# A change to a kernel

A Trainium2 kernel in raw Bass. Each change is traced through the code before it is run; then its result is given, and at the end why.

## The inputs

From the reference program:

~~~python
kernel_name = 'mk_conv_attn_hybrid_d2_conv_nchw128_340f67'
~~~

The reference program's inputs, by name, type and shape:

~~~text
x: float32 [8, 128, 64, 64]
L0_conv_W_in: float32 [128, 512]
L0_conv_conv_w: float32 [256, 2]
L0_conv_conv_b: float32 [256]
L0_conv_W_x: float32 [256, 40]
L0_conv_W_dt: float32 [8, 256]
L0_conv_b_dt: float32 [256]
L0_conv_A_log: float32 [256, 16]
L0_conv_D: float32 [256]
L0_conv_W_out: float32 [256, 128]
L0_conv_gn_gamma: float32 [128]
L0_conv_gn_beta: float32 [128]
L1_attn_W1: float32 [256, 16]
L1_attn_b1: float32 [16]
L1_attn_w2: float32 [16, 1]
L1_attn_b2: float32 [1]
L1_ffn_gate_w: float32 [64, 128]
L1_ffn_gate_b: float32 [64]
L1_ffn_weight1: float32 [64, 129, 512]
L1_ffn_weight2: float32 [64, 513, 128]
~~~

## The kernel

This version passes the check below. Parts that the changes do not touch are left out, as marked.

~~~python
from contextlib import ExitStack
import concourse.bass as bass
from concourse import mybir
ALU = mybir.AluOpType
ACT = mybir.ActivationFunctionType
AX = mybir.AxisListType
F32 = mybir.dt.float32
C = 128
L = 4096
DI = 256
NS = 16
T = 1024
NCH = L // T
SUP = 2048
NA = 16
NE = 64
# ... lines 17 to 20 left out
NDX = 6
NG32 = DI // 8
# ... lines 23 to 27 left out
class Sem:
    def __init__(self, handle):
        self.h, self.n, self.at = handle, 0, {}
    def tick(self, key, step=1):
# ... lines 32 to 37 stand in the diff
    def wait_ge(self, sem, key):
        value = sem.at[key] if key in sem.at or self.e is not COUNTING else 1
        if self.passed.get(sem, 0) < value:
            self.e.wait_ge(sem.h, value)
            self.passed[sem] = value
# ... lines 43 to 46 left out
    tensor_tensor = tensor_scalar = scalar_tensor_tensor = tensor_tensor_scan = tensor_copy = op
    tensor_reduce = bn_stats = bn_aggr = reciprocal = max = match_replace = memset = affine_select = op
COUNTING = Counting()
# ... lines 50 to 56 stand in the diff
            ("SP", "xl xo go bo xr do eo B C rt rx v0 mvo nl to xs fs fl xn el t1o xto lgo gl Gx bias W")):
        for _op in _ops.split():
            ENGINE[_op] = _engine
    TOOK = {"x2": 0.7, "z2": 0.62, "d3": 1.1, "l1": 4.7, "q": 1.16, "t2a": 0.65, "G1a": 3.8, "avv": 0.72, "dnv": 0.75,
# ... lines 61 to 63 left out
            "e3v": 1.65, "e4a": 0.72, "e4v": 0.77, "G0": 4.6, "G1": 2.5, "G1b": 4.4, "G1c": 4.4, "G1d": 4.7,
            "G3v": 0.72, "G4": 0.5, "x1": 2.1, "z1": 1.05, "d1": 2.1, "d2": 1.05, "y": 2.1, "mo": 2.1, "g2": 0.3,
# ... lines 66 to 71 stand in the diff
    RANK = {"S": 0, "ex": 0, "F": 0, "avv": 0, "dnv": 0, "q": 1, "av": 1, "dn": 1, "y": 2, "T": 5, "T4": 5,
            "rt": 0, "rx": 0, "B": 0, "C": 0, "e0": 1, "e0v": 1, "e1": 1, "e1v": 1, "x3": 2, "z3": 2, "d1v": 2,
            "d2v": 2, "d2n": 2, "d4": 2, "k1": 2}
    LAND, STORE, LOAD, SEM = 9.5, 3.0, 4.0, 0.15
    def __init__(self, NB):
        self.NB = NB
        self.order, self.bank, self.uses = [], {}, [0] * 8
        self.misc, self.closer, self.sums = [5, 6, 7], {}, 0
        self.slot, self.slot_before, self.users, self.ring = {}, {}, [None] * NTH, 0
        self.half, self.half_before = [None, None], {}
        self.ex_before, self.ex_user = {}, [None, None]
        self.e_before, self.last_e = {}, [None, None, None]
        self.xn_use, self.xn_last = {}, []
        self.needs, self.ends, self.clock = {}, {}, dict.fromkeys(("ACT", "DVE", "PE", "SP"), 0.0)
        self.bank4 = None
        names = ["T", "F", "S", "ex", "av", "avv", "convl", "x1", "conv", "gate", "low", "soft", "out", "rt", "rx", "BC", "q",
                 "scan", "y", "v", "vl", "norm", "nl", "pro0", "pro1", "fl", "xn", "el", "ea", "eb", "side", "gl", "Gx", "W"]
        self.streams = {n: [] for n in names}
        for b in range(NB):
            for g in range(NCH):
                self.project(b, g)
            self.scan(b)
            self.norm(b)
        for b in range(NB):
            for I in (1, 0):
                self.attention(b, I)
                self.epilogue(b, I)
        for a in range(NB // 2):
            self.gate(a)
        self.add("W", "bias", after=[("e1v", NB - 1, 0, 3)])
        for gi in range(NW):
            self.add("W", "W", gi, after=[("Gx", NB // 2 - 1, 0), ("dn", NB - 1, 0, 7)])
        self.run()
        self.tail()
    def add(self, stream, op, *k, after=()):
        st = (op, *k)
        assert st not in self.needs, st
        self.needs[st] = [x if isinstance(x[1], (int, float)) and isinstance(x[0], tuple) else (x, self.SEM)
# ... lines 110 to 115 stand in the diff
        add, last = self.add, 2 * g + 1
        n = NCH * NG32
        gone, normed = [], b - 2 if b >= 2 and g == 0 else 0 if b == 1 and g == 1 else -1
        if normed >= 0:
            gone = [(op, normed, kk) for kk in T0_ORDER[6:] for op in ("p4g", "p4f")] + [
# ... lines 121 to 126 left out
        for s in (2 * g, 2 * g + 1):
# ... lines 128 to 148 left out
            add("low", "d1", b, s, after=[("x3", b, s, 1)])
            add("low", "d1v", b, s, after=[("d1", b, s)] + (
                [("d2", *prev, 1), (("bo", *prev), self.STORE)] if has else []))
            two = (b, s - 2) if s > 1 else (b - 1, s + 6)
# ... lines 153 to 163 stand in the diff
        add("soft", "k1", b, last, after=[("l1", b, g)])
        add("soft", "do", b, last, after=[("k1", b, last)])
        add("soft", "eo", b, last, after=[("k1", b, last)])
# ... lines 167 to 174 left out
        add, n = self.add, NCH * NG32
# ... lines 176 to 216 left out
        add, NB = self.add, self.NB
# ... lines 218 to 251 left out
        add = self.add
# ... lines 253 to 281 left out
        add, m2 = self.add, jb % 2
# ... lines 283 to 292 left out
        pair, before = jb // 2, (b - 1, 0) if I else (b, 1)
        lo = max(0, (jb - 1) * 128 - I * SUP)
        wait = 1.4 if (jb - 1) * 128 >= I * SUP else 0.2
# ... lines 296 to 307 left out
        add, n = self.add, 8 * (I + 1) - 1
# ... lines 309 to 331 left out
        add = lambda *x, **k: self.add("side", *x, **k)
# ... lines 333 to 350 left out
        self.bank[key] = (i, self.uses[i])
        self.uses[i] += 1
    def bank_for(self, st):
# ... lines 354 to 357 left out
        found = [self.emptied(i) for i in self.misc]
        found = [f for f in found if f]
        return min(found, key=lambda f: f[1]) if found else None
    def emptied(self, i):
# ... lines 362 to 365 left out
    def run(self):
        heads = {n: 0 for n in self.streams}
        left = sum(len(x) for x in self.streams.values())
        while left:
            found = {}
            for name, todo in self.streams.items():
                if heads[name] == len(todo):
                    continue
                st = todo[heads[name]]
                at = 0.0
                for dep, late in self.needs[st]:
                    if dep not in self.ends:
                        break
                    at = max(at, self.ends[dep] + late)
                else:
                    if st[0] in self.EMPTIES or st[0] == "y":
                        bank = self.bank_for(st)
# ... lines 383 to 389 stand in the diff
            engine = min(start, key=lambda e: start[e])
            able = [f for f in found[engine] if f[0] <= start[engine] + 0.01]
            _, _, name, st = min(able, key=lambda f: (f[1], f[0]))
# ... lines 393 to 396 left out
    def put(self, st, start):
# ... lines 398 to 401 left out
        if op in self.EMPTIES:
            i, _ = self.bank_for(st)
# ... lines 404 to 414 left out
    def took(self, op, *k):
        if op in ("T", "T4", "F", "S", "ex"):
            _, I, jb = k[:3]
            w = SUP - max(0, jb * 128 - I * SUP)
            return {"T": 0.19 + 0.000833 * w, "T4": 0.2 + 0.00333 * w, "F": 0.84 + 0.0021 * w, "S": 0.1 + 0.00205 * w,
                    "ex": 0.22 + 0.000833 * w}[op]
# ... lines 421 to 426 stand in the diff
    def slots(self, key, w):
        if w > 1024:
# ... lines 429 to 440 left out
    def tail(self):
        NB = self.NB
# ... lines 443 to 467 left out
def hybrid_kernel(nc, NB, x, W_in, conv_w, conv_b, W_x, W_dt, b_dt, A_log, D, W_out, gn_gamma, gn_beta,
                  W1, b1, w2, b2, gate_w, gate_b, we1, we2, out):
    ctx = ExitStack()
    with ctx:
        def sb(name, shape, dt=F32):
            return ctx.enter_context(nc.sbuf_tensor(name, shape, dt))
        TR = ctx.enter_context(nc.psum_tensor("banks", [128, 8, 512], F32))
        def dram(name, shape):
            return nc.dram_tensor(name, shape, F32, kind="Internal").ap()
# ... lines 477 to 484 left out
        ident = sb("ident", [128, 128])
# ... lines 486 to 489 left out
        Wx = sb("Wx", [128, 2, 40])
        Wdt = sb("Wdt", [128, DI])
        Wo = sb("Wo", [128, 4, C])
        sel = sb("sel", [128, 4, 32])
        W1f = sb("W1f", [128, 8, NA])
        W1g = sb("W1g", [128, 8, NA])
        w2b = sb("w2b", [128, 4, 32])
        gw = sb("gw", [128, NE])
        gmask = sb("gmask", [128, 4])
        rmask = sb("rmask", [128, 8])
        cb = sb("cb", [128, 2])
        cbh = sb("cbh", [128, 2])
        bdt = sb("bdt", [128, 2])
        Dv = sb("Dv", [128, 4])
        An = sb("An", [128, NG32])
        gam = sb("gam", [128, 2])
        b1r = sb("b1r", [128, 1])
        w2r = sb("w2r", [128, 1])
# ... lines 508 to 513 stand in the diff
            a = top[0]
            top[0] += n
            assert top[0] <= ARENA, top[0]
# ... lines 517 to 520 left out
        DXR = [cut(T) for _ in range(NDX)]
# ... lines 522 to 526 left out
        BC = cut(512)
        shared = top[0]
        TZ, XC = halves(cut(T)), halves(cut(T))
        EV, MV2 = cut(2 * T), cut(2 * T)
        E8, MB = ([halves(v[:, T * e:T * e + T]) for e in range(2)] for v in (EV, MV2))
# ... lines 532 to 538 left out
        TH = [cut(SUP) for _ in range(NTH)]
# ... lines 540 to 544 left out
        EPa = [cut(512) for _ in range(2)]
        EPb, EPd = cut(512), cut(512)
        ST = cut(NG32)
# ... lines 548 to 556 left out
        wxl = TH[3][:, 0:2 * 40].rearrange("p (k n) -> p k n", k=2)
        w1l = TH[4][:, 0:2 * NA].rearrange("p (k n) -> p k n", k=2)
        al = TH[5][:, 0:NG32]
# ... lines 560 to 566 left out
        PT = arena[:, 18432:18432 + NE * NB].rearrange("p (e b) -> p e b", b=NB)
# ... lines 568 to 580 left out
        plan = Plan(NB)
        ORDER, BANK = plan.order, plan.bank
# ... lines 583 to 591 stand in the diff
            S(n) for n in ("pad_ve", "x_in", "xc_out", "gt_out", "bc_out", "xr_in"))
        dt_out, dx_out, b_in, mo_out, mo_in, t0x_in, t0_out, xn_out, f_out, xn_in, t0l_in, t1_out = (
            several(n) for n in ("dt_out", "dx_out", "b_in", "mo_out", "mo_in", "t0x_in", "t0_out", "xn_out", "f_out",
                                 "xn_in", "t0l_in", "t1_out"))
        dt_in, dx_in, f_in = several("dt_in", NDT), several("dx_in", NDX), several("f_in", 8)
        c_in, yg_in, x2_out, lg_out = (S(n) for n in ("c_in", "yg_in", "x2_out", "lg_out"))
        tanh, score, exped, masked, filled_th = (S(n) for n in ("tanh", "score", "exped", "masked", "th_filled"))
        xth, zth, soft_ac, ln_ac, decay, t0_ac = (S(n) for n in ("xth", "zth", "soft_ac", "ln_ac", "decay", "t0_ac"))
# ... lines 600 to 605 stand in the diff
            S("lgl_in"), [S("xt_in0"), S("xt_in1")], S("top_ve"), S("gexp_ac"))
        bias_in, w_in, gelu_ac, oe_ve = (
            S("bias_in"), [S(f"w_in{i}") for i in range(NW)], S("gelu_ac"), S("oe_ve"))
# ... lines 609 to 627 left out
        def group(w):
            u, gg = w // 8, PERM[w % 8]
            return w // NG32, 8 * (u % 4) + gg, gg
        def dt_slot(b, w):
            return (b * NCH * NG32 + w) % NDT
        def dx_slot(b, w):
            return (b * NCH * NG32 + w) % NDX
# ... lines 635 to 645 left out
        def written(q_, *key):
            i, u = BANK[key]
            q_.wait_ge(filled[i], u + 1)
        def evacuated(q_, *key):
            i, u = BANK[key]
            q_.wait_ge(emptied[i], u + 1)
        def piece_before(b, t, back):
            return (b, t - back) if t >= back else (b - 1, t - back + 8)
        def shared_left(q_, b):
            if b + 1 < NB:
                s = 2 * plan.early(b + 1) - 1
                for x in (s - 1, s):
                    q_.wait_ge(dt_out[x % 2], (b + 1, x))
                    q_.wait_ge(dx_out[x % 2], (b + 1, x))
# ... lines 660 to 668 left out
        def tensor(e):
            q_ = Waits(e)
            def opened(key):
                i, u = BANK[key]
# ... lines 673 to 683 stand in the diff
                    t = e.transpose(TR[:, i, 128 * j:128 * j + 128], src[j], ident[:, :])
                t.then_inc(f.h, f.tick(u))
            for op, *k in ORDER:
# ... lines 687 to 695 left out
                elif op == "z1":
                    b, t, h = k
                    i, f, u = opened((op, *k))
# ... lines 699 to 704 stand in the diff
                    e.matmul(TR[0:40, i, :], Wx[:, 0, :], XC[:, 0, :], start=True, stop=False)
                    e.matmul(TR[0:40, i, :], Wx[:, 1, :], XC[:, 1, :], start=False, stop=True).then_inc(f.h, f.tick(u))
                elif op == "d2":
                    b, t, h = k
                    evacuated(q_, "d1", b, t)
                    i, f, u = opened((op, *k))
                    e.matmul(TR[:, i, :], Wdt[32:40, h * 128:h * 128 + 128], BC[32:40, :], start=True,
# ... lines 712 to 717 stand in the diff
                        for w in (2 * p, 2 * p + 1):
                            _, _, gg = group(w)
# ... lines 720 to 863 left out
                elif op in ("H", "O"):
# ... lines 865 to 881 left out
                    if go >= 0:
# ... lines 883 to 894 left out
                        e.transpose(TR[:, i, 0:128], OR, ident[:, :]).then_inc(f.h, f.tick(u))
# ... lines 896 to 901 left out
                elif op == "oe":
# ... lines 903 to 905 left out
                    e.transpose(TR[:, i, 0:128], acc[:, 2 * a * NE:2 * a * NE + 2 * NE],
                                ident[:, :]).then_inc(f.h, f.tick(u))
                elif op == "fo":
# ... lines 909 to 911 left out
                    for c in range(8):
                        i, f, u = opened(("fo", b, c))
                        e.matmul(TR[:, i, :], OE[lo:lo + NE, 128 * (b // 2):128 * (b // 2) + 128],
                                 MTs[b // 2][lo:lo + NE, chunk(c)], start=True, stop=True).then_inc(f.h, f.tick(u))
        def vector(e):
            q_ = Waits(e)
            def full(key):
# ... lines 919 to 952 stand in the diff
                    v = e.bn_stats(B4[n][:, j, :], TR[:, i, 128 * j:128 * j + 128])
                v.then_inc(bn_ve.h, bn_ve.tick((*key, "s")))
# ... lines 955 to 958 left out
            def normed(key, n, dst):
# ... lines 960 to 964 left out
                v.then_inc(emptied[i].h, emptied[i].tick(u + 1))
            for op, *k in ORDER:
                if op == "x0":
                    b = k[0]
                    if b:
                        written(q_, "z1", b - 1, 7, 1)
                    e.memset(XS[:, 0:1], 0.0).then_inc(pad_ve.h, pad_ve.tick(b))
# ... lines 972 to 980 stand in the diff
                elif op == "z3":
                    b, t, h = k
                    i, f, u = full(("z1", *k))
# ... lines 984 to 989 stand in the diff
                    if t or b:
                        q_.wait_ge(bc_out, piece_before(b, t, 1))
                    e.tensor_copy(BC[0:40, :], TR[0:40, i, :]).then_inc(f.h, f.tick(u))
                elif op == "d2v":
                    b, t, h = k
                    i, f, u = full(("d2", *k))
                    if t > 1 or b:
                        q_.wait_ge(dt_out[t % 2], piece_before(b, t, 2))
# ... lines 998 to 1001 left out
                elif op == "d2n":
                    b, t = k
                    s = t % 2
                    if t > 1 or b:
                        q_.wait_ge(dx_out[s], piece_before(b, t, 2))
                    for h in range(2):
                        evacuated(q_, "d2", *k, h)
                    e.tensor_scalar(MB[s], E8[s], 0.0, None, ALU.max).then_inc(soft_ve.h, soft_ve.tick((*k, "max")))
                    q_.wait_ge(soft_ve, (*k, "max"))
                    e.scalar_tensor_tensor(out=E8[s], in0=MB[s], scalar=-2.0, in1=E8[s], op0=ALU.mult,
                                           op1=ALU.add).then_inc(soft_ve.h, soft_ve.tick((*k, "neg")))
# ... lines 1013 to 1023 stand in the diff
                elif op == "k1":
                    b, t = k
                    s = t % 2
                    q_.wait_ge(ln_ac, (b, t // 2))
                    e.tensor_tensor(E8[s], E8[s], MB[s], ALU.add).then_inc(dt_ve.h, dt_ve.tick((*k, "dt")))
# ... lines 1029 to 1031 left out
                    e.tensor_tensor(MB[s], XC if s else TZ, E8[s], ALU.mult).then_inc(dt_ve.h, dt_ve.tick(tuple(k)))
                elif op == "u":
                    b, w = k
                    c, _, _ = group(w)
# ... lines 1036 to 1038 left out
                    e.tensor_tensor(DXR[x], DXR[x], BR[c % 2], ALU.mult).then_inc(u_ve.h, u_ve.tick(tuple(k)))
                elif op == "h":
                    b, w = k
                    c, g, _ = group(w)
                    x = dx_slot(b, w)
# ... lines 1044 to 1050 stand in the diff
                    b, w = k
                    _, g, _ = group(w)
                    q_.wait_ge(scan_ve, tuple(k))
                    e.tensor_copy(ST[:, g:g + 1], DXR[dx_slot(b, w)][:, T - 1:T]).then_inc(st_ve.h,
                                                                                         st_ve.tick(tuple(k)))
                elif op == "c":
                    b, w = k
                    c, _, _ = group(w)
# ... lines 1059 to 1065 stand in the diff
                    b, n = k
                    i, f, u = full(("y", *k))
                    kb = n % 4
                    q_.wait_ge(yg_in, (*k, "gate"))
                    e.scalar_tensor_tensor(out=YZ[kb], in0=YZ[kb], scalar=Dv[:, kb:kb + 1], in1=TR[:, i, :],
                                           op0=ALU.mult, op1=ALU.add).then_inc(f.h, f.tick(u))
                    q_.wait_ge(f, u)
                    e.tensor_tensor(YZ[kb], YZ[kb], GT, ALU.mult).then_inc(gate_ve.h, gate_ve.tick(tuple(k)))
# ... lines 1074 to 1335 left out
                elif op == "fo":
# ... lines 1337 to 1339 left out
                    for c in range(8):
                        i, f, u = full(("fo", b, c))
                        e.tensor_tensor(t_[:, chunk(c)], t_[:, chunk(c)], TR[:, i, :],
# ... lines 1343 to 1351 stand in the diff
                    if t % 2 == 0 and h == 0:
                        norm_left(q_, b, t // 2)
                    if t or b:
                        before = piece_before(b, t, 1)
                        written(q_, "d1", *before)
                        q_.wait_ge(xc_out, before)
# ... lines 1358 to 1365 stand in the diff
                        q_.wait_ge(soft_ve, (b, t - 1))
                    elif t or b:
                        q_.wait_ge(dt_ve, piece_before(b, t, 2))
                    written(q_, "z1", *k)
                    e.activation(TZ[:, h, :], TR[:, BANK[("z1", *k)][0], :], ACT.Tanh,
# ... lines 1371 to 1378 stand in the diff
                    e.activation(EV, EV, ACT.Ln, bias=1.0).then_inc(ln_ac.h, ln_ac.tick((b, g)))
                elif op == "q":
# ... lines 1381 to 1386 stand in the diff
                elif op == "t2a":
                    b, n = k
# ... lines 1389 to 1392 left out
                    e.activation(TT[s], M[s], ACT.Tanh, scale=0.5).then_inc(t0_ac.h, t0_ac.tick((b, n)))
                elif op == "T":
# ... lines 1395 to 1404 left out
                    e.activation(TH[plan.slot[key][q]][:, lo:SUP], Fq[:, I * SUP + lo:I * SUP + SUP], ACT.Tanh,
                                 bias=gcol(b, jb, 4 * q + m)).then_inc(tanh.h, tanh.tick(tuple(k)))
                elif op == "T4":
                    b, I, jb, m = k
                    cs, _ = cols(b, I, jb)
# ... lines 1410 to 1412 left out
                    e.activation(t4[:, :, 0:w], t4[:, :, 0:w], ACT.Tanh).then_inc(tanh.h, tanh.tick((*k, 0)))
                elif op == "ex":
# ... lines 1415 to 1421 left out
                    e.activation(EX[jb % 2][:, cs:SUP], S4[:, cs - sh:SUP - sh], ACT.Exp,
                                 bias=b2r[:, 0:1]).then_inc(exped.h, exped.tick(tuple(k)))
                elif op == "G1a":
                    a = k[0]
                    q_.wait_ge(top_ve, (a, "neg"))
                    e.activation(MTs[a], LG, ACT.Exp, bias=T8[:, 9:10],
                                 accum_out=T8[:, 10:11]).then_inc(gexp_ac.h, gexp_ac.tick(a))
                elif op == "H":
                    gi = k[0]
                    i, u = BANK[("ht", gi)]
                    q_.wait_ge(emptied[i], u + 1)
# ... lines 1433 to 1436 left out
        def gpsimd(e):
            q_ = Waits(e)
            def step(ins, name):
                ins.then_inc(po_const.h, po_const.tick(name))
                q_.wait_ge(po_const, name)
            step(e.memset(ident[:, :], 0.0), 0)
            step(e.affine_select(out=ident[:, :], in_=ident[:, :], compare_op=ALU.not_equal, fill=1.0, base=0,
                                 pattern=[[-1, 128]], channel_multiplier=1), 1)
            e.memset(gmask[:], 1.0 / 32)
# ... lines 1446 to 1451 stand in the diff
            step(e.affine_select(out=gmask[:, :], in_=gmask[:, :], compare_op=ALU.is_ge, fill=0.0, base=31,
                                 pattern=[[32, 4]], channel_multiplier=-1), 8)
            step(e.affine_select(out=pick[:, :], in_=pick[:, :], compare_op=ALU.is_equal, fill=0.0, base=-96,
# ... lines 1455 to 1459 left out
            for op, *k in ORDER:
# ... lines 1461 to 1472 left out
                elif op == "ex":
                    b, I, jb = k
                    cs, diag = cols(b, I, jb)
                    if diag:
                        q_.wait_ge(exped, tuple(k))
                        e.affine_select(out=EX[jb % 2][:, cs:cs + 128], in_=EX[jb % 2][:, cs:cs + 128],
                                        compare_op=ALU.is_gt, fill=0.0, base=0, pattern=[[1, 128]],
# ... lines 1480 to 1490 stand in the diff
                (gam[:, 0:1], gn_gamma.rearrange("(p a) -> p a", a=1)),
# ... lines 1492 to 1504 stand in the diff
                    if t or b:
                        written(q_, "z1", *piece_before(b, t, 1), 1)
# ... lines 1507 to 1512 stand in the diff
                    e.dma_start(rows3(xcd[k[0]], k[1]), XC).then_inc(xc_out.h, xc_out.tick(tuple(k), 16))
                elif op == "go":
                    for h in range(2):
                        evacuated(q_, "z1", *k, h)
                    e.dma_start(rows3(gtd[k[0]], k[1]), TZ).then_inc(gt_out.h, gt_out.tick(tuple(k), 16))
                elif op == "bo":
                    evacuated(q_, "d1", *k)
                    e.dma_start(bcd[k[0]][:, chunk(k[1])], BC[0:2 * NS, :]).then_inc(bc_out.h,
                                                                                   bc_out.tick(tuple(k), 16))
                elif op == "xr":
                    b, g = k
                    q_.wait_ge(xc_out, (b, 2 * g))
                    q_.wait_ge(soft_ve, (b, 2 * g + 1))
                    e.dma_start(TZ, rows3(xcd[b], 2 * g)).then_inc(xr_in.h, xr_in.tick((b, g), 16))
                elif op == "do":
                    b, t = k
                    q_.wait_ge(dt_ve, (b, t, "dt"))
                    e.dma_start(rows3(dtd[b], t), E8[t % 2]).then_inc(dt_out[t % 2].h,
                                                                     dt_out[t % 2].tick((b, t), 16))
                elif op == "eo":
                    b, t = k
                    q_.wait_ge(dt_ve, (b, t))
                    e.dma_start(rows3(dxd[b], t), MB[t % 2]).then_inc(dx_out[t % 2].h,
                                                                     dx_out[t % 2].tick((b, t), 16))
                elif op == "B":
                    b, c = k
                    q_.wait_ge(bc_out, (b, 2 * c + 1))
# ... lines 1540 to 1542 left out
                    e.dma_start(BR[c % 2], bcd[b][0:NS, T * c:T * c + T].unsqueeze(1).to_broadcast(
                        [NS, 8, T])).then_inc(b_in[c % 2].h, b_in[c % 2].tick((b, c), 16))
# ... lines 1545 to 1735 left out
        ctx.enter_context(nc.allow_non_contiguous_dma(reason="small constants, strided rows"))
# ... lines 1737 to 1746 left out
def kernel(**inputs):
# ... lines 1748 to 1753 left out
    for name in _INS:
        a = _np.ascontiguousarray(inputs[name])
        arrays[f"in_{name}_dram"] = a
        args.append(nc.dram_tensor(f"in_{name}_dram", a.shape, _mybir.dt.from_np(a.dtype), kind="ExternalInput").ap())
# ... lines 1758 to 1762 left out
~~~

## The check

Each version is built for the chip and then run in the instruction-level simulator with its race detector on. The run must end, and the outputs must be finite and agree with the reference within bounds. A version can fail by a data race, a semaphore race, a deadlock, NaN or inf, wrong values, a read of memory that it has not written, or a refusal by the build. The simulator fills memory that was never written with NaN and refuses most reads of bytes that still belong to an earlier tile. The race detector takes semaphore waits and drains, with what follows from them, as order. Queue order serves between TensorE's matmuls and transposes, except in the row-tile case below; on another engine it does not order a compute instruction's write after an earlier compute instruction's read, whatever the distance. It also counts as data races, when nothing orders them, two engines on one PSUM bank and 32-partition quadrant, reads included; two matmuls from different row tiles of one tiling mode into one bank and quadrant; and two Pool instructions in which different Q7 cores both read or both write the same 16 partitions, the cores being counted from each operand's start partition. A wait on an engine's compute instruction covers its earlier compute instructions. Most reads of SBUF or PSUM bytes last written under another tensor's name are refused, padding included.

## Change 1, to the kernel above

~~~diff
--- before.py
+++ after.py
@@ -32,6 +32,17 @@
         self.n += step
         assert self.at.setdefault(key, self.n) == self.n, key
         return step
+class Each(dict):
+    def __missing__(self, key):
+        return key
+    def __contains__(self, key):
+        return True
+class Uses(Sem):
+    def __init__(self, handle):
+        super().__init__(handle)
+        self.at = Each()
+    def tick(self, key, step=1):
+        return step
 class Waits:
     def __init__(self, e):
         self.e, self.passed = e, {}
@@ -50,7 +61,7 @@
 class Plan:
     ENGINE = {}
     for _engine, _ops in (
-            ("ACT", "T T4 ex x2 z2 d3 l1 q t2a G1a"),
+            ("ACT", "T T4 ex x2 z2 d3 d4a l1 q t2a G1a"),
             ("DVE", "F avv dnv x0 x3 z3 d1v d2v d2n d4 k1 u h c k v1 mov g1 g2v t1 t2 p1v p2v p3v p4g p4f e0v "
                     "e1v e2v e3v e4a e4v G0 G1 G1b G1c G1d G3v G4"),
             ("PE", "S av dn x1 z1 d1 d2 y mo g2 p1 p2 p3g p3f e0 e1 e2 e3 e4 G2 G3"),
@@ -66,6 +77,7 @@
             "p1": 1.1, "p2": 1.1, "p3g": 1.05, "p3f": 1.05, "e0": 2.5, "e1": 1.1, "e2": 1.1, "e3": 1.1, "e4": 1.05,
             "G2": 1.1, "G3": 2.5, "dn": 2.3, "v0": 2.4, "nl": 1.2, "Gx": 1.2, "bias": 1.2, "W": 1.2}
     ISSUE = 0.6
+    LIGHT = {"x2": 1.4, "x3": 0.75, "d1v": 0.65, "d2v": 1.3, "d4a": 2.3, "d4": 2.2, "k": 0.25}
     EMPTIES = {"x1": "x3", "z1": "z3", "d1": "d1v", "d2": "d2v", "mo": "mov", "g2": "g2v", "p1": "p2v", "p2": "p3v",
                "p3g": "p4g", "p3f": "p4f", "e0": "e0v", "e1": "e1v", "e2": "e3v", "e3": "e4a", "e4": "e4v",
                "G2": "G3v", "G3": "G4"}
@@ -110,6 +122,13 @@
                           for x in after]
         self.streams[stream].append(st)
         return st
+    def light(self, b, s):
+        return b == 0 or b == 1 and s < 2 * self.early(1)
+    def engine(self, st):
+        op, k = st[0], st[1:]
+        if op in ("d1v", "d2v") and self.light(*k[:2]) or op == "k" and k[0] == 0:
+            return "ACT"
+        return self.ENGINE[op]
     def early(self, b):
         return 0 if b == 0 else 1 if b == 1 else NCH
     def project(self, b, g):
@@ -153,11 +172,16 @@
             for h in range(2):
                 add("low", "d2", b, s, h, after=[("d1v", b, s)])
                 add("low", "d2v", b, s, h, after=[("d2", b, s, h)] + (
-                    [(("do", *two), self.STORE)] if two[0] >= 0 else []) + (gone if s % 2 == 0 else []))
-            add("low", "d2n", b, s, after=[("d2v", b, s, 1)] + (
-                [(("eo", *two), self.STORE)] if two[0] >= 0 else []))
-            add("low", "d3", b, s, after=[("d2n", b, s)])
-            add("low", "d4", b, s, after=[("d3", b, s), (("go", b, s), self.STORE)])
+                    [((op, *two), self.STORE) for op in ("do", "eo")] if two[0] >= 0 else []) + (gone if s % 2 == 0 else []))
+            if self.light(b, s):
+                add("low", "d3", b, s, after=[("d2v", b, s, 1)])
+                add("low", "d4a", b, s, after=[("d3", b, s), (("go", b, s), self.STORE)])
+                add("low", "d4", b, s, after=[("d4a", b, s)])
+            else:
+                add("low", "d2n", b, s, after=[("d2v", b, s, 1)] + (
+                    [(("eo", *two), self.STORE)] if two[0] >= 0 else []))
+                add("low", "d3", b, s, after=[("d2n", b, s)])
+                add("low", "d4", b, s, after=[("d3", b, s), (("go", b, s), self.STORE)])
             add("out", "bo", b, s, after=[("d1v", b, s)])
         add("soft", "xr", b, g, after=[("d4", b, last), (("xo", b, last - 1), self.STORE)])
         add("soft", "l1", b, g, after=[("d4", b, last)])
@@ -383,7 +407,7 @@
                         if bank is None:
                             continue
                         at = max(at, bank[1])
-                    found.setdefault(self.ENGINE[st[0]], []).append((at, self.RANK.get(st[0], 3), name, st))
+                    found.setdefault(self.engine(st), []).append((at, self.RANK.get(st[0], 3), name, st))
             assert found, [(todo[heads[n]], [d for d, _ in self.needs[todo[heads[n]]] if d not in self.ends])
                            for n, todo in self.streams.items() if heads[n] < len(todo)]
             start = {e: max(self.clock[e], min(f[0] for f in c)) for e, c in found.items()}
@@ -421,6 +445,8 @@
         if op == "av":
             lo = max(0, 256 * k[2] - k[1] * SUP)
             return 2.1 if lo <= 512 * k[3] else 1.2
+        if op in self.LIGHT and (k[0] == 0 if op == "k" else self.light(*k[:2])):
+            return self.LIGHT[op]
         return self.TOOK.get(op, self.ISSUE)
     def shifted(self, jb, cs):
         return SUP - cs <= 1024 and jb % 2 == 0
@@ -508,6 +534,7 @@
         b2r = sb("b2r", [128, 1])
         gb = sb("gb", [128, 1])
         mhalf = sb("mhalf", [128, 4])
+        neg1 = sb("neg1", [128, 1])
         arena = sb("arena", [128, ARENA])
         top = [0]
         def cut(n):
@@ -583,9 +610,9 @@
         def S(name):
             return Sem(ctx.enter_context(nc.semaphore(name)))
         filled = [S(f"bank{i}_filled") for i in range(8)]
-        emptied = [S(f"bank{i}_emptied") for i in range(8)]
-        const_in, po_const, ve_const, ac_const, pe_const = (
-            S(n) for n in ("const_in", "po_const", "ve_const", "ac_const", "pe_const"))
+        emptied = [Uses(ctx.enter_context(nc.semaphore(f"bank{i}_emptied"))) for i in range(8)]
+        const_in, early_in, po_const, ve_const, ac_const, pe_const = (
+            S(n) for n in ("const_in", "early_in", "po_const", "ve_const", "ac_const", "pe_const"))
         def several(name, n=2):
             return [S(f"{name}{i}") for i in range(n)]
         pad_ve, x_in, xc_out, gt_out, bc_out, xr_in = (
@@ -600,6 +627,7 @@
         tx_ve, soft_ve, dt_ve, u_ve, scan_ve, st_ve, cu_ve, gate_ve, mo_ve, gn_ve, t0_ve, f_ve = (
             S(n) for n in ("tx_ve", "soft_ve", "dt_ve", "u_ve", "scan_ve", "st_ve", "cu_ve", "gate_ve", "mo_ve",
                            "gn_ve", "t0_ve", "f_ve"))
+        st_ac = S("st_ac")
         gn_po, ln_po, y_mm, t0_mm, t1_mm = (S(n) for n in ("gn_po", "ln_po", "y_mm", "t0_mm", "t1_mm"))
         bn_ve, g_ve, rd_ve, t1_ve = (S(n) for n in ("bn_ve", "g_ve", "rd_ve", "t1_ve"))
         lgl_in, xt_in, top_ve, gexp_ac = (
@@ -673,11 +701,7 @@
                 if u:
                     q_.wait_ge(emptied[i], u)
                 return i, filled[i], u + 1
-            q_.wait_ge(const_in, "all")
-            q_.wait_ge(po_const, "all")
             q_.wait_ge(ve_const, "early")
-            e.transpose(TR[:, 7, 0:NE], EPa[0][0:NE, 0:C], ident[0:NE, 0:NE]).then_inc(pe_const.h, pe_const.tick("gw"))
-            q_.wait_ge(ve_const, "all")
             def turn4(key, src):
                 i, f, u = opened(key)
                 for j in range(4):
@@ -699,6 +723,11 @@
                     e.matmul(TR[:, i, :], WinS[:, h * 128:h * 128 + 128], XS[:, 1:513], start=True,
                              stop=True).then_inc(f.h, f.tick(u))
                 elif op == "d1":
+                    if k == [0, 1]:
+                        q_.wait_ge(const_in, "all")
+                        q_.wait_ge(po_const, "all")
+                        e.transpose(TR[:, 4, 0:NE], EPa[0][0:NE, 0:C], ident[0:NE, 0:NE]).then_inc(
+                            pe_const.h, pe_const.tick("gw"))
                     i, f, u = opened((op, *k))
                     for h in range(2):
                         evacuated(q_, "x1", *k, h)
@@ -712,6 +741,7 @@
                              stop=True).then_inc(f.h, f.tick(u))
                 elif op == "y":
                     b, p = k
+                    q_.wait_ge(ve_const, "all")
                     i, f, u = opened(("y", b, p // 4)) if p % 4 == 0 else (5, filled[5], BANK[("y", b, p // 4)][1] + 1)
                     q_.wait_ge(cu_ve, (b, 2 * p + 1))
                     for half in range(2):
@@ -919,34 +949,36 @@
                 i, u = BANK[key]
                 q_.wait_ge(filled[i], u + 1)
                 return i, emptied[i], u + 1
-            q_.wait_ge(const_in, "all")
+            for j in range(4):
+                e.memset(TR[:, 2 * j:2 * j + 2, :], 0.0)
+            q_.wait_ge(early_in, "all")
             e.tensor_copy(WinS[:, :], wil[:, DI:2 * DI])
             cw2 = cwrow.rearrange("p (d k) -> p k d", k=2)
             for j in range(2):
                 e.tensor_tensor(Wc[:, j, :], wil[:, 0:DI], cw2[:, j, :], ALU.mult)
+            e.tensor_scalar(cbh[:, :], cb[:, :], 0.5, None, ALU.mult)
             e.tensor_scalar(Wx[:, :, 0:16], wxl[:, :, 8:24], 0.25, None, ALU.mult)
             e.tensor_scalar(Wx[:, :, 16:32], wxl[:, :, 24:40], 0.5, None, ALU.mult)
-            e.tensor_scalar(Wx[:, :, 32:40], wxl[:, :, 0:8], 0.5, None, ALU.mult)
-            e.tensor_scalar(Dv[:, :], Dv[:, :], 0.5, None, ALU.mult)
-            e.tensor_scalar(Wo[:, :, :], Wo[:, :, :], 0.5, None, ALU.mult)
-            e.memset(sel[:, :, :], 0.0).then_inc(ve_const.h, ve_const.tick("sel"))
-            e.tensor_scalar(cbh[:, :], cb[:, :], 0.5, None, ALU.mult)
-            e.tensor_copy(W1f[:, :, :], w1l[:, 0:1, :].to_broadcast([128, 8, NA]))
-            e.memset(w2b[:, :, :], 0.0).then_inc(ve_const.h, ve_const.tick("w2b"))
-            e.tensor_copy(W1g[:, :, :], w1l[:, 1:2, :].to_broadcast([128, 8, NA]))
-            q_.wait_ge(po_const, "all")
-            q_.wait_ge(ve_const, "w2b")
-            for m in range(4):
-                e.tensor_reduce(sel[:, m, 8 * m:8 * m + 8], ident[:, :].rearrange("p (n c) -> p c n", c=8), AX.X,
-                                ALU.add)
-                e.tensor_scalar(w2b[:, m, 8 * m:8 * m + 8], rmask[:, :], w2r[:, 0:1], None, ALU.mult)
-            for j in range(4):
-                z = e.memset(TR[:, 2 * j:2 * j + 2, :], 0.0)
-            z.then_inc(ve_const.h, ve_const.tick("early"))
-            q_.wait_ge(ac_const, "al")
-            e.tensor_scalar(An[:, :], al, -1.0, None, ALU.mult)
-            q_.wait_ge(pe_const, "gw")
-            e.tensor_copy(gw[:, :], TR[:, 7, 0:NE]).then_inc(ve_const.h, ve_const.tick("all"))
+            e.tensor_scalar(Wx[:, :, 32:40], wxl[:, :, 0:8], 0.5, None, ALU.mult).then_inc(ve_const.h,
+                                                                                          ve_const.tick("early"))
+            def later_constants():
+                q_.wait_ge(const_in, "all")
+                q_.wait_ge(po_const, "all")
+                e.tensor_scalar(Dv[:, :], Dv[:, :], 0.5, None, ALU.mult)
+                e.tensor_scalar(Wo[:, :, :], Wo[:, :, :], 0.5, None, ALU.mult)
+                e.memset(sel[:, :, :], 0.0)
+                e.tensor_copy(W1f[:, :, :], w1l[:, 0:1, :].to_broadcast([128, 8, NA]))
+                e.memset(w2b[:, :, :], 0.0).then_inc(ve_const.h, ve_const.tick("w2b"))
+                e.tensor_copy(W1g[:, :, :], w1l[:, 1:2, :].to_broadcast([128, 8, NA]))
+                q_.wait_ge(ve_const, "w2b")
+                for m in range(4):
+                    e.tensor_reduce(sel[:, m, 8 * m:8 * m + 8], ident[:, :].rearrange("p (n c) -> p c n", c=8), AX.X,
+                                    ALU.add)
+                    e.tensor_scalar(w2b[:, m, 8 * m:8 * m + 8], rmask[:, :], w2r[:, 0:1], None, ALU.mult)
+                q_.wait_ge(ac_const, "al")
+                e.tensor_scalar(An[:, :], al, -1.0, None, ALU.mult)
+                q_.wait_ge(pe_const, "gw")
+                e.tensor_copy(gw[:, :], TR[:, 4, 0:NE]).then_inc(ve_const.h, ve_const.tick("all"))
             def stats(key, n):
                 i, f, u = full(key)
                 for j in range(4):
@@ -972,9 +1004,10 @@
                 elif op == "x3":
                     b, t, h = k
                     q_.wait_ge(xth, tuple(k))
-                    e.tensor_scalar(XC[:, h, :], XC[:, h, :], 1.0, None, ALU.add).then_inc(tx_ve.h,
-                                                                                          tx_ve.tick(tuple(k)))
-                    q_.wait_ge(tx_ve, tuple(k))
+                    if not plan.light(b, t):
+                        e.tensor_scalar(XC[:, h, :], XC[:, h, :], 1.0, None, ALU.add).then_inc(tx_ve.h,
+                                                                                              tx_ve.tick(tuple(k)))
+                        q_.wait_ge(tx_ve, tuple(k))
                     i, f, u = full(("x1", *k))
                     e.scalar_tensor_tensor(out=XC[:, h, :], in0=TR[:, i, :], scalar=cb[:, h:h + 1], in1=XC[:, h, :],
                                            op0=ALU.add, op1=ALU.mult).then_inc(f.h, f.tick(u))
@@ -984,6 +1017,8 @@
                     q_.wait_ge(zth, tuple(k))
                     e.scalar_tensor_tensor(out=TZ[:, h, :], in0=TZ[:, h, :], scalar=1.0, in1=TR[:, i, :],
                                            op0=ALU.add, op1=ALU.mult).then_inc(f.h, f.tick(u))
+                elif op in ("d1v", "d2v", "k") and plan.engine((op, *k)) == "ACT":
+                    pass
                 elif op == "d1v":
                     b, t = k
                     i, f, u = full(("d1", *k))
@@ -1013,11 +1048,16 @@
                 elif op == "d4":
                     b, t = k
                     s = t % 2
+                    if k == [0, 1]:
+                        later_constants()
                     q_.wait_ge(soft_ac, tuple(k))
-                    q_.wait_ge(gt_out, tuple(k))
-                    e.tensor_scalar(TZ, E8[s], 1.0, -1.0, ALU.add, ALU.add).then_inc(soft_ve.h,
-                                                                                    soft_ve.tick((*k, "one")))
-                    q_.wait_ge(soft_ve, (*k, "one"))
+                    if plan.light(b, t):
+                        q_.wait_ge(soft_ac, (*k, "one"))
+                    else:
+                        q_.wait_ge(gt_out, tuple(k))
+                        e.tensor_scalar(TZ, E8[s], 1.0, -1.0, ALU.add, ALU.add).then_inc(soft_ve.h,
+                                                                                        soft_ve.tick((*k, "one")))
+                        q_.wait_ge(soft_ve, (*k, "one"))
                     e.tensor_tensor(TZ, E8[s], TZ, ALU.subtract).then_inc(soft_ve.h, soft_ve.tick((*k, "rest")))
                     q_.wait_ge(soft_ve, (*k, "rest"))
                     e.tensor_tensor(MB[s], MB[s], TZ, ALU.add).then_inc(soft_ve.h, soft_ve.tick(tuple(k)))
@@ -1044,7 +1084,7 @@
                     q_.wait_ge(u_ve, tuple(k))
                     q_.wait_ge(decay, tuple(k))
                     if c:
-                        q_.wait_ge(st_ve, (b, w - NG32))
+                        q_.wait_ge(st_ve if b else st_ac, (b, w - NG32))
                     e.tensor_tensor_scan(DXR[x], DTR[dt_slot(b, w)], DXR[x], ST[:, g:g + 1] if c else 0.0,
                                          ALU.mult, ALU.add).then_inc(scan_ve.h, scan_ve.tick(tuple(k)))
                 elif op == "k":
@@ -1059,7 +1099,7 @@
                     x = dx_slot(b, w)
                     q_.wait_ge(scan_ve, tuple(k))
                     if c < NCH - 1:
-                        q_.wait_ge(st_ve, tuple(k))
+                        q_.wait_ge(st_ve if b else st_ac, tuple(k))
                     q_.wait_ge(c_in, (b, c))
                     e.tensor_tensor(DXR[x], DXR[x], CR, ALU.mult).then_inc(cu_ve.h, cu_ve.tick(tuple(k)))
                 elif op == "v1":
@@ -1343,9 +1383,6 @@
                                         ALU.add).then_inc(f.h, f.tick(u))
         def scalar(e):
             q_ = Waits(e)
-            q_.wait_ge(const_in, "all")
-            e.activation(al, al, ACT.Exp).then_inc(ac_const.h, ac_const.tick("al"))
-            q_.wait_ge(ve_const, "all")
             for op, *k in ORDER:
                 if op == "x2":
                     b, t, h = k
@@ -1358,8 +1395,46 @@
                         if t % 2 == 0:
                             q_.wait_ge(dt_ve, before)
                     written(q_, "x1", *k)
+                    light = plan.light(b, t)
                     e.activation(XC[:, h, :], TR[:, BANK[("x1", *k)][0], :], ACT.Tanh, bias=cbh[:, h:h + 1],
-                                 scale=0.5).then_inc(xth.h, xth.tick(tuple(k)))
+                                 scale=0.5).then_inc(xth.h, xth.tick((*k, "tanh") if light else tuple(k)))
+                    if light:
+                        q_.wait_ge(xth, (*k, "tanh"))
+                        e.activation(XC[:, h, :], XC[:, h, :], ACT.Identity, bias=1.0).then_inc(xth.h,
+                                                                                               xth.tick(tuple(k)))
+                elif op == "d1v" and plan.light(*k):
+                    b, t = k
+                    written(q_, "d1", *k)
+                    if t or b:
+                        q_.wait_ge(bc_out, piece_before(b, t, 1))
+                    i, u = BANK[("d1", *k)]
+                    e.activation(BC[0:40, :], TR[0:40, i, :], ACT.Identity).then_inc(emptied[i].h,
+                                                                                   emptied[i].tick(u + 1))
+                elif op == "d2v" and plan.light(*k[:2]):
+                    b, t, h = k
+                    s = t % 2
+                    written(q_, "d2", *k)
+                    if t > 1 or b:
+                        q_.wait_ge(dt_out[s], piece_before(b, t, 2))
+                        q_.wait_ge(dx_out[s], piece_before(b, t, 2))
+                    i, u = BANK[("d2", *k)]
+                    e.activation(MB[s][:, h, :], TR[:, i, :], ACT.Relu, bias=bdt[:, h:h + 1])
+                    e.activation(E8[s][:, h, :], TR[:, i, :], ACT.Abs, bias=bdt[:, h:h + 1]).then_inc(
+                        emptied[i].h, emptied[i].tick(u + 1))
+                elif op == "d4a":
+                    b, t = k
+                    q_.wait_ge(soft_ac, tuple(k))
+                    q_.wait_ge(gt_out, tuple(k))
+                    q_.wait_ge(po_const, 6)
+                    e.activation(TZ, E8[t % 2], ACT.Identity, bias=1.0).then_inc(soft_ac.h, soft_ac.tick((*k, "add")))
+                    q_.wait_ge(soft_ac, (*k, "add"))
+                    e.activation(TZ, TZ, ACT.Identity, bias=neg1[:, 0:1]).then_inc(soft_ac.h, soft_ac.tick((*k, "one")))
+                elif op == "k" and k[0] == 0:
+                    b, w = k
+                    _, g, _ = group(w)
+                    q_.wait_ge(scan_ve, tuple(k))
+                    e.activation(ST[:, g:g + 1], DXR[dx_slot(b, w)][:, T - 1:T], ACT.Identity).then_inc(
+                        st_ac.h, st_ac.tick(tuple(k)))
                 elif op == "z2":
                     b, t, h = k
                     if t % 2:
@@ -1371,8 +1446,17 @@
                                  scale=0.5).then_inc(zth.h, zth.tick(tuple(k)))
                 elif op == "d3":
                     b, t = k
-                    q_.wait_ge(soft_ve, (*k, "neg"))
-                    e.activation(E8[t % 2], E8[t % 2], ACT.Exp).then_inc(soft_ac.h, soft_ac.tick(tuple(k)))
+                    light = plan.light(b, t)
+                    if k == [0, 0]:
+                        q_.wait_ge(const_in, "all")
+                        e.activation(al, al, ACT.Exp).then_inc(ac_const.h, ac_const.tick("al"))
+                    if light:
+                        for h in range(2):
+                            evacuated(q_, "d2", *k, h)
+                    else:
+                        q_.wait_ge(soft_ve, (*k, "neg"))
+                    e.activation(E8[t % 2], E8[t % 2], ACT.Exp, scale=-1.0 if light else 1.0).then_inc(
+                        soft_ac.h, soft_ac.tick(tuple(k)))
                 elif op == "l1":
                     b, g = k
                     q_.wait_ge(soft_ve, (b, 2 * g + 1))
@@ -1381,6 +1465,7 @@
                     b, w = k
                     _, g, _ = group(w)
                     s = dt_slot(b, w)
+                    q_.wait_ge(ve_const, "all")
                     q_.wait_ge(dt_in[s], (b, w))
                     e.activation(DTR[s], DTR[s], ACT.Exp,
                                  scale=An[:, g:g + 1]).then_inc(decay.h, decay.tick(tuple(k)))
@@ -1446,6 +1531,7 @@
             e.memset(rmask[:], 1.0)
             e.memset(ones[:], 1.0)
             e.memset(pick[:], 1.0)
+            e.memset(neg1[:], -1.0)
             step(e.memset(mhalf[:], -0.5), 6)
             step(e.affine_select(out=gmask[:, :], in_=gmask[:, :], compare_op=ALU.is_ge, fill=0.0, base=0,
                                  pattern=[[-32, 4]], channel_multiplier=1), 7)
@@ -1480,11 +1566,12 @@
                                         channel_multiplier=-1).then_inc(masked.h, masked.tick(tuple(k)))
         def sync(e):
             q_ = Waits(e)
-            loads = [
+            early = [
                 (wil, W_in), (cwrow, conv_w.rearrange("d k -> (d k)").partition_broadcast(128)),
                 (cb[:, :], conv_b.rearrange("(h p) -> p h", p=128)),
                 (wxl, W_x.rearrange("(k p) n -> p k n", p=128)), (Wdt[32:40, :], W_dt),
-                (bdt[:, :], b_dt.rearrange("(h p) -> p h", p=128)),
+                (bdt[:, :], b_dt.rearrange("(h p) -> p h", p=128))]
+            loads = [
                 (Dv[0:64, :], D.rearrange("(k p) -> p k", p=64)), (Dv[64:128, :], D.rearrange("(k p) -> p k", p=64)),
                 (Wo[0:64, :, :], W_out.rearrange("(k p) n -> p k n", p=64)),
                 (Wo[64:128, :, :], W_out.rearrange("(k p) n -> p k n", p=64)),
@@ -1492,13 +1579,13 @@
                 (gam[:, 1:2], gn_beta.rearrange("(p a) -> p a", a=1)),
                 (w1l, W1.rearrange("(k p) n -> p k n", p=128)), (b2r[:, :], b2.partition_broadcast(128)),
                 (EPa[0][0:NE, 0:C], gate_w), (gb[0:NE, :], gate_b.rearrange("(p a) -> p a", a=1)),
-                (gb[NE:2 * NE, :], gate_b.rearrange("(p a) -> p a", a=1))]
-            loads.append((b1r[:, :], b1.rearrange("(p a) -> p a", a=1).unsqueeze(0).to_broadcast([8, NA, 1])))
-            loads.append((w2r[:, :], w2.unsqueeze(0).to_broadcast([8, NA, 1])))
+                (gb[NE:2 * NE, :], gate_b.rearrange("(p a) -> p a", a=1)),
+                (b1r[:, :], b1.rearrange("(p a) -> p a", a=1).unsqueeze(0).to_broadcast([8, NA, 1])),
+                (w2r[:, :], w2.unsqueeze(0).to_broadcast([8, NA, 1]))]
             for n in range(NS):
                 loads.append((al[8 * n:8 * n + 8, :], A_log.rearrange("(g c) n -> n c g", c=8)[n]))
-            for n, (dst, src) in enumerate(loads):
-                e.dma_start(dst, src).then_inc(const_in.h, const_in.tick("all" if n == len(loads) - 1 else n, 16))
+            for n, (dst, src) in enumerate(early):
+                e.dma_start(dst, src).then_inc(early_in.h, early_in.tick("all" if n == len(early) - 1 else n, 16))
             for op, *k in ORDER:
                 if op == "xl":
                     b, t = k
@@ -1507,6 +1594,10 @@
                     d = (e.dma_start(XS[:, 0:513], xd[b][:, 512 * t - 1:512 * t + 512]) if t
                          else e.dma_start(XS[:, 1:513], xd[b][:, 0:512]))
                     d.then_inc(x_in.h, x_in.tick((b, t), 16))
+                    if k == [0, 0]:
+                        for n, (dst, src) in enumerate(loads):
+                            e.dma_start(dst, src).then_inc(const_in.h,
+                                                           const_in.tick("all" if n == len(loads) - 1 else n, 16))
                 elif op == "xo":
                     for h in range(2):
                         evacuated(q_, "x1", *k, h)
~~~

### Trace

1. Hunks in order.
- `Each`/`Uses`: a semaphore whose key is its own value; used for `emptied[0..7]`.
- `Plan`: new op `d4a` on ACT, `LIGHT` times, `light()`, `engine()`. For light pieces `d1v` and `d2v` go to ACT, and `k` goes to ACT for b=0.
- `project`: light pieces drop `d2n`, and `d2v` waits for both `do` and `eo`.
- New `neg1` [128,1], semaphores `early_in` and `st_ac`.
- PE: start waits only for `"early"`; the gate transpose moves from bank 7 to bank 4, into `d1` (0,1); `y` waits `"all"`.
- DVE: constants split into an early part and `later_constants()` at `d4` (0,1); `x3`, `d4`, `h`, `c` altered.
- ACT: prologue removed; `x2`, `d3` and `q` altered; `d1v`, `d2v`, `d4a`, `k` added.
- Pool: `neg1` memset. SP: loads split, the second part after `xl` (0,0).

2. `Uses`. Can two engines increment `emptied[i]` out of turn? `tick(u + 1)` returns 1 and a wait uses u or u+1 itself. Use 0 of a bank: no wait, fill, one increment to 1. Use 1: PE does `q_.wait_ge(emptied[i], 1)`, fills, and the evacuating engine first waits `filled[i], 2`. So an ACT increment for `d1` and a DVE increment for a later `x1` of that bank are chained through PE: values come in the order of uses. The old assertion also tied one value to each u+1. The counting pass cannot disagree, since `__contains__` is always true. No different increment can meet the wait.

3. Early constants. DVE memsets all eight banks, waits `early_in "all"` (6 DMAs, 96), writes `WinS`, `Wc`, `cbh`, `Wx`, and the last increments `"early"`. PE waits it, and a wait covers earlier DVE instructions, memsets included. ACT in `x2` (0,0,0) reads `cbh` after `written(q_, "x1", ...)`, filled by PE after `"early"`, so order carries over. `bdt` and `Wdt` are in `early` too, and the same chain reaches ACT's `d2v` and PE's `d2`. `cb` for `x3` is covered by DVE's own wait.

4. Late constants: deadlock? SP issues `loads` after `xl` (0,0), which needs at most `x0` from DVE, placed after the early part. ACT stalls at `d3` (0,0) on `const_in`, then writes `al` and increments `ac_const`. PE at `d1` (0,1) waits `const_in`, `po_const`, transposes, increments `pe_const`. DVE at `d4` (0,1) waits for all these. `d4` (0,1) follows `d4a`, `d3`, `d2v`, `d2`, `d1v`, `d1` of (0,1) in the `low` stream, so PE and ACT reach their parts without needing it. No cycle.

5. Who reads late constants before `"all"`? PE: `x1`, `z1`, `d1`, `d2` use `Wc`, `WinS`, `Wx`, `Wdt`; the first `ident` use is behind `po_const "all"`. `y` waits `"all"`, and `mo` and the rest come after in PE's queue. ACT's `An` is behind `ve_const "all"` in `q`. DVE's `Dv` is read in `g`, long after `later_constants`, with waits on later DVE instructions between. The `"sel"` tick is gone; the printed `w2b` wait covers its memset, and whether a left-out line waits on `"sel"` cannot be seen.

6. Bank 4. The gate transpose writes 128x64 there; DVE copies after `pe_const "gw"`. The printed misc banks are 5, 6, 7 and `y` uses 5, so moving off bank 7 is needed now that projection is running. Other users of bank 4 are left out, but attention work follows `"all"`. The memset of bank 4 precedes `"early"`, so no conflict shows. Aliases of `EPa[0]`, `TH[4]`, `TH[5]` with projection buffers: the printed cuts put `TZ`, `XC`, `EV`, `MV2` before `TH`, but lines 532 to 538 are left out.

7. Light `x2`/`x3`. ACT writes tanh, ticks `(*k, "tanh")`, waits on it, adds 1.0 in place and ticks `tuple(k)`; DVE waits the second. ACT's PSUM read of the `x1` bank is thus finished before DVE's read. `bias=1.0` is already used by `l1`.

8. Light `d1v`. ACT overwrites `BC[0:40]`: readers are `bo` of the last piece (`bc_out` waited) and PE's earlier `d2` (it precedes this `d1` on PE, covered by `written`). PE's `d2` then waits `evacuated "d1"`. At b=1, s=2 the writer becomes DVE: PE's `d2` (1,1) waited for ACT's copy and precedes `d1` (1,2), which DVE waits for.

9. Light `d2v`/`d3`. For (0,2): s=0, waits `dt_out[0]` and `dx_out[0]` for (0,0), so both `E8[0]` and `MB[0]` are stored. For (1,0) the key is (0,6). Relu goes to `MB`, Abs to `E8`, the latter increments `emptied`; the former is earlier on ACT and so covered. Does it need `gone`? Its part under `normed >= 0` is empty for b=0 and for b=1, g=0, the only light ones. `d3` waits both evacuations, including its own engine's, then exp with scale -1.0: exp(-|v|), which equals the old exp(v-2max(v,0)). `MB`=max(v,0) is also the same.

10. `d4a`. `TZ` still holds the gate until `gt_out (b,t)`, which ACT waits. `po_const` 6 covers the earlier `neg1` memset on Pool. ACT writes E+1, waits, then adds -1 and ticks `"one"`. DVE waits `"one"`, subtracts in place and goes on as before. The rounding to E+1 is kept, since the two additions are separate instructions. `z2` of the odd piece waits `soft_ve (b,t-1)`, after `d4`.

11. `k` for b=0. w in chunk 0: ACT waits `scan_ve`, writes `ST[:, g]`, ticks `st_ac`. `h` in chunk 1 waits `st_ac (0, w-NG32)`; `c` waits `st_ac` before overwriting `DXR`. Rewriting `ST[:, g]` in chunk 1 follows `scan_ve` of the scan that read it. For b=1 DVE writes `ST[:, g]` after `h` of chunk 3, b=0, waited ACT's last write. The early branch `pass` on DVE and the ACT branch use matching conditions.

12. Plan. `d2v` now depends on `eo`, matching ACT's `dx_out` wait; `d1v` depends on `bo`; `d4a` on `go`. The global ORDER therefore respects every new wait. `norm_left` in `x2` stays on ACT ahead of its writes to `E8` and `MB`, and `shared_left` waits on `dt_out` and `dx_out` of (1,0) and (1,1), after all light work there.

13. Weighing. No fault is found in printed lines. The riskiest new access is ACT's write to `MB[s]`, formerly `d2n`'s on DVE; `q_.wait_ge(dx_out[s], piece_before(b, t, 2))` closes it. What remains open is left-out aliasing of late-loaded scratch and a possible left-out `"sel"` wait. The forecast is a pass.

Verdict before the run: it passes the check (chance of passing: 78 in 100).

### Result

The version passed the check.

## Why change 1 passed

A near version failed with a data race:

~~~text
RaceCondition: Single-core race (core 0)
READ(neg1) without proper synchronization with prior op WRITE(neg1) which is Pool instruction #12, but this READ is only synchronized with Pool instructions through #4.
Prior Instruction I-66747 :  PL Memset out=[dt.float32@neg1_set:[[1, 128], [1, 1]]] mode=Const constant=3212836864 
Current Instruction I-56165 : ACT Activation wait:S[soft_ac]>=2 out=[dt.float32@arena_set+16900:[[54552, 128], [1, 1024]]] in=[dt.float32@arena_set+16900:[[54552, 128], [1, 1024]], dt.float32@neg1_set:[[1, 128], [1, 1]], 1, 0] func=ActivationFunctionType.Identity  update:S[soft_ac]++1
~~~

From that version to this one:

~~~diff
--- before.py
+++ after.py
@@ -1426,4 +1426,5 @@
                     q_.wait_ge(soft_ac, tuple(k))
                     q_.wait_ge(gt_out, tuple(k))
+                    q_.wait_ge(po_const, 6)
                     e.activation(TZ, E8[t % 2], ACT.Identity, bias=1.0).then_inc(soft_ac.h, soft_ac.tick((*k, "add")))
                     q_.wait_ge(soft_ac, (*k, "add"))
~~~

The easiest place to break was `neg1`. Pool fills it with `e.memset(neg1[:], -1.0)`, which carries no increment; ACT reads it as `bias=neg1[:, 0:1]` in `d4a`. The change also deletes ACT's opening waits on `const_in` "all" and `ve_const` "all", so nothing at the head of ACT's queue stands for Pool's constants any more.

The line that keeps it right is `q_.wait_ge(po_const, 6)` in `d4a`. Key 6 is ticked by `step(e.memset(mhalf[:], -0.5), 6)`, the Pool instruction printed right after the `neg1` memset. The stated check rule says a wait on an engine's compute instruction covers its earlier compute instructions, so the wait on `mhalf` covers `neg1`.

The near version differs only by that line. Its message names the pair: memset I-66747 (Pool #12, constant 3212836864, which is -1.0 in fp32) and ACT activation I-56165, ordered with Pool only through #4. That instruction waited on `soft_ac` alone, ACT's own semaphore, which says nothing about Pool. The rule that an unordered write and read is a race is the check's, shown in the message; the Trainium skill likewise says that engines run in parallel and synchronise only through semaphores.

The other moved work, as far as it can be followed in printed lines, holds by printed waits, such as `dx_out[s]` before ACT rewrites `MB[s]`.

On a chip. No chip run of this version is shown, and a pass in the simulator leaves that open.

The trace in hindsight. The forecast was right. Step 10 decided it: it closes `neg1` with `po_const` 6, though step 13 ranked the `MB[s]` write as riskier, and the near run failed on `neg1`.

Step 5 is false in "`Dv` is read in `g`": the read stands under `elif op == "v1":`.

Step 12's "therefore respects every new wait" does not follow from the plan's dependencies alone, though the conclusion holds: the waits on `const_in`, `po_const` and `ve_const` are not operations of `Plan`; step 4 and the printed ticks close those.

Steps 5, 6 and 13 rested on left-out lines for a `"sel"` wait and for scratch aliasing; the pass settles both for the simulator. Step 4 on `xl` and step 12 on `norm_left` also used left-out parts.

To carry over. When a change removes an engine's opening waits on constants and adds a constant that this engine reads, find the writer's next increment on a compute instruction and check that a wait on it stands before the first read; a wait on the reader's own semaphore does not order the other engine's write.
